# One-hot building for the node-table accumulation: from three engines with per-slot compares to one broadcast VectorE compare fed by a ScalarE copy

A Trainium2 kernel in raw Bass, reviewed for correctness before it was run.

## The reference

~~~python
import numpy as np
import jax
import jax.numpy as jnp
def _softmax(x, axis=-1):
    return jax.nn.softmax(x, axis=axis)
def _gelu(x):
    return jax.nn.gelu(x, approximate=True)
def _silu(x):
    return jax.nn.silu(x)
def _sigmoid(x):
    return jax.nn.sigmoid(x)
def _layernorm(x, axis=-1, eps=1e-05):
    m = jnp.mean(x, axis=axis, keepdims=True)
    v = jnp.var(x, axis=axis, keepdims=True)
    return (x - m) / jnp.sqrt(v + eps)
def _scatter_add(tgt, idx, src, axis=0):
    return tgt.at[idx].add(src)
def _segment_sum(src, seg, n):
    return jax.ops.segment_sum(src, seg, n)
kernel_name = 'mk_gnn_resnorm_d1_gnn_r8_c74cbb'
def setup_inputs(seed: int=0):
    np.random.seed(seed)
    _w = jnp.asarray
    def _rec_inputs():
        import jax
        import jax.numpy as jnp
        _gk = jax.random.key(seed)
        x = -0.0003713 + 1 * jax.random.normal(jax.random.fold_in(_gk, 1), (6250, 256), jnp.float32)
        src = jax.random.randint(jax.random.fold_in(_gk, 2), (100000,), 0, 6250, jnp.int32)
        dst = jnp.minimum((6250 * jax.random.uniform(jax.random.fold_in(_gk, 3), (100000,)) ** 2.0).astype(jnp.int32), 49999)
        _o = jnp.argsort(dst, stable=True)
        src = src[_o]
        dst = dst[_o]
        edge_attr_64 = 0.000189758 + 1.00013 * jax.random.normal(jax.random.fold_in(_gk, 12), (100000, 64), jnp.float32)
        return (x, src, dst, edge_attr_64)
    x, src, dst, edge_attr_64 = _rec_inputs()
    def _L0_gnn_setup():
        import jax, jax.numpy as jnp
        import numpy as np
        N_NODES = 6250
        N_EDGES = 100000
        NODE_IN = 256
        EDGE_OUT = 64
        GLOBAL_IN = 128
        NODE_OUT = 256
        HIDDEN = 512
        N_GRAPHS = 64
        key = jax.random.key(seed)
        ks = jax.random.split(key, 8)
        x = jax.random.normal(ks[0], (N_NODES, NODE_IN), dtype=jnp.float32)
        edge_index = jax.random.randint(ks[1], (2, N_EDGES), 0, N_NODES, dtype=jnp.int64)
        edge_attr = jax.random.normal(ks[2], (N_EDGES, EDGE_OUT), dtype=jnp.float32)
        u = jax.random.normal(ks[3], (N_GRAPHS, GLOBAL_IN), dtype=jnp.float32)
        batch = jnp.sort(jax.random.randint(ks[4], (N_NODES,), 0, N_GRAPHS, dtype=jnp.int64))
        in_dim = NODE_IN + EDGE_OUT + GLOBAL_IN
        b1s = 1.0 / np.sqrt(in_dim)
        b2s = 1.0 / np.sqrt(HIDDEN)
        W1 = jax.random.uniform(ks[5], (in_dim, HIDDEN), dtype=jnp.float32, minval=-b1s, maxval=b1s)
        b1 = jnp.zeros((HIDDEN,), dtype=jnp.float32)
        W2 = jax.random.uniform(ks[6], (HIDDEN, NODE_OUT), dtype=jnp.float32, minval=-b2s, maxval=b2s)
        b2 = jnp.zeros((NODE_OUT,), dtype=jnp.float32)
        return {'x': x, 'edge_index': edge_index, 'edge_attr': edge_attr, 'u': u, 'batch': batch, 'W1': W1, 'b1': b1, 'W2': W2, 'b2': b2}
    _L0_gnn_all = _L0_gnn_setup()
    _L0_gnn_in = {k: v for k, v in _L0_gnn_all.items() if k in ('u', 'W1', 'b1', 'W2', 'b2')}
    del _L0_gnn_all
    return {'x': x, 'src': src, 'dst': dst, 'edge_attr_64': edge_attr_64, 'L0_gnn_u': _L0_gnn_in['u'], 'L0_gnn_W1': _L0_gnn_in['W1'], 'L0_gnn_b1': _L0_gnn_in['b1'], 'L0_gnn_W2': _L0_gnn_in['W2'], 'L0_gnn_b2': _L0_gnn_in['b2']}
def reference(x, src, dst, edge_attr_64, L0_gnn_u, L0_gnn_W1, L0_gnn_b1, L0_gnn_W2, L0_gnn_b2):
    import jax
    import jax.numpy as jnp
    def _L0_gnn_ref(x, edge_index, edge_attr, u, batch, W1, b1, W2, b2):
        import jax, jax.numpy as jnp
        import numpy as np
        N_NODES = 6250
        N_EDGES = 100000
        NODE_IN = 256
        EDGE_OUT = 64
        GLOBAL_IN = 128
        NODE_OUT = 256
        HIDDEN = 512
        N_GRAPHS = 64
        n = x.shape[0]
        src = edge_index[0]
        sums = jax.ops.segment_sum(edge_attr, src, num_segments=n)
        counts = jax.ops.segment_sum(jnp.ones((edge_attr.shape[0],), edge_attr.dtype), src, num_segments=n)
        edge_attr_agg = sums / jnp.maximum(counts, 1.0)[:, None]
        u_expanded = u[batch]
        combined = jnp.concatenate([x, edge_attr_agg, u_expanded], axis=1)
        h = jax.nn.relu(combined @ W1 + b1)
        return h @ W2 + b2
    edge_index = jnp.stack([src, dst])
    batch0 = jnp.zeros((6250,), jnp.int32)
    x = _layernorm(x + _L0_gnn_ref(x, edge_index, edge_attr_64, L0_gnn_u, batch0, L0_gnn_W1, L0_gnn_b1, L0_gnn_W2, L0_gnn_b2), axis=-1)
    return x
_drawn_inputs = setup_inputs
def setup_inputs(seed=0):
    import zlib
    import numpy as np
    out = dict(_drawn_inputs(seed))
    spreads = {'L0_gnn_b1': (0.0, 0.1), 'L0_gnn_b2': (0.0, 0.1)}
    factors = {}
    for name, (base, spread) in spreads.items():
        noise = np.random.default_rng([zlib.crc32(name.encode()), seed]).standard_normal(out[name].shape)
        drawn = base * np.exp(spread * noise) if base else spread * noise
        out[name] = jnp.asarray(drawn.astype(out[name].dtype))
    for name, factor in factors.items():
        out[name] = (out[name] * factor).astype(out[name].dtype)
    return out
~~~

## The kernel before

This version passed the check below.

Parts that the change does not touch are left out, as marked.

~~~python
from contextlib import ExitStack
import concourse.bass as bass
from concourse import mybir
F32 = mybir.dt.float32
F32R = mybir.dt.float32r
BF16 = mybir.dt.bfloat16
I16 = mybir.dt.int16
I32 = mybir.dt.int32
U32 = mybir.dt.uint32
ALU = mybir.AluOpType
ACT = mybir.ActivationFunctionType
AX = mybir.AxisListType
P = 128
NODES, DIM = 6250, 256
EDGES, FEAT = 100000, 64
HID = 512
EPS = 1e-5
NP = 125
COLS = NODES // NP
BUCKETS = COLS // 2
ROW = FEAT + 1
XPART = 112
KX = DIM // P
KH = HID // P
FULL = EDGES // P
PART_ROWS = EDGES - FULL * P
BT = 4
CB = 4
CT = BT * CB
CHUNKS = -(-(FULL + 1) // CT)
TILES = CHUNKS * CT
BATCHES = CHUNKS * CB
HALF_T = CT // 2
GROUP = 5
SLOTS = GROUP
assert (BT * P + BUCKETS * (GROUP - 1)) // GROUP <= P
MOST_GROUPS = (BT * P + BUCKETS * (GROUP - 1)) // GROUP
PART = 3 * FEAT + 4
AUX = FEAT + 4
ONE, NODE = 3 * FEAT, 3 * FEAT + 2
GROW = SLOTS * PART
SUPERS = (BATCHES * MOST_GROUPS + BUCKETS * (P - 1)) // P
ZERO_SUPER = SUPERS
TRASH = (SUPERS + 1) * P
TRASH_SLOTS = CB
ZTRASH = TRASH + TRASH_SLOTS * P
SORT_ROWS = ZTRASH + BUCKETS * P
E1 = BUCKETS + 1
PAD = 16
SOON = 24
MAGIC = 12582912.0
FAR = 1.0e6
BIN = BUCKETS * CT
BANK_COLS = 512 // ROW
PAIR_BANKS = -(-BUCKETS // BANK_COLS)
BANKS = 2 * PAIR_BANKS
SUP_BUFS = 4
SUP_TURNS = SUPERS // SUP_BUFS
DVE_SLOTS = 3
POOL_SLOT = 3
ACT_SLOT = 4
TURN = 3
TURNS = CHUNKS // TURN
assert CHUNKS == TURNS * TURN + 1
X_PIECES = 8
X_PIECE = COLS * DIM // X_PIECES
B2_FROM, B2_TO = 12, 37
assert (B2_TO - B2_FROM) * 2 == COLS
STEPS = COLS // 2
PAIR = 10
PAIRS = STEPS // PAIR
NW = 2 * NP
def build(nc, x, src, attr, u, w1, b1, w2, b2, out):
    sorted_rows = nc.dram_tensor("sorted_rows", [SORT_ROWS, GROW], BF16, kind="Internal").ap()
    first_d = nc.dram_tensor("first_d", [BATCHES, E1], BF16, kind="Internal").ap()
    jump_d = nc.dram_tensor("jump_d", [BATCHES, E1], F32, kind="Internal").ap()
    where_d = nc.dram_tensor("where_d", [2, 2 * P], I32, kind="Internal").ap()
    src_main = src[0:FULL * P].rearrange("(p t) -> p t", p=P)
    attr_main = attr[0:FULL * P, :].rearrange("(p t) f -> p (t f)", p=P)
    x_v = x.rearrange("(p c) d -> p (c d)", p=NP)
# ... lines 81 to 83 left out
    with ctx:
        def sb(name, shape, dt=F32):
            return ctx.enter_context(nc.sbuf_tensor(name, shape, dt))
        def edge_sb(name, shape, dt=F32):
            return edge_ctx.enter_context(nc.sbuf_tensor(name, shape, dt))
        def pb(name, shape, dt=F32):
            return ctx.enter_context(nc.psum_tensor(name, shape, dt))
        def sem(name):
            return ctx.enter_context(nc.semaphore(name))
        ident = sb("ident", [P, P])
        b2_all = sb("b2_all", [P, DIM])
        eps_col = sb("eps_col", [P, 1])
        where_row = sb("where_row", [1, 2 * 2 * P], I32)
        node_of = sb("node_of", [P, 2 * P], I16)
        pre = sb("pre", [P, COLS * HID // P * NP])
        stats = sb("stats", [P, 2, 2, 6])
        mv = sb("mv", [P, 2, 2, 2])
        std = sb("std", [P, 2, 2])
        rstd = sb("rstd", [P, 2, 2])
        shift = sb("shift", [P, 2, 2])
        rcount = sb("rcount", [P, COLS])
        zeros = sb("zeros", [P, P], BF16)
        w1x = edge_sb("w1x", [P, KX, HID])
        xt = edge_sb("xt", [P, KX, NP])
        u_col = edge_sb("u_col", [P, 1])
        b1_col = edge_sb("b1_col", [P, KH])
        hid_bias = edge_sb("hid_bias", [P, KH])
        x_stage = [edge_sb(f"x_stage{a}", [P, DIM]) for a in range(TURN)]
        tri = edge_sb("tri", [P, P], BF16)
        tri_strict = edge_sb("tri_strict", [P, P], BF16)
        ones = edge_sb("ones", [P, P], BF16)
        group_size = edge_sb("group_size", [P, P], BF16)
        place_of = edge_sb("place_of", [P, SLOTS * P], I16)
        pos = edge_sb("pos", [P, TILES])
        picked = edge_sb("picked", [P, BATCHES])
# ... lines 119 to 125 left out
        aux = [edge_sb(f"aux{a}", [P, CT, AUX], BF16) for a in range(TURN)]
        perm = [edge_sb(f"perm{s}", [P, BT, SLOTS * P], BF16) for s in range(CB)]
        payload = [edge_sb(f"payload{s}", [P, GROW], BF16) for s in range(CB)]
        lane_i = edge_sb("lane_i", [P, 1], I32)
# ... lines 130 to 155 left out
        H_AT = (COLS * KH * NP * 4 - CHUNKS * BIN * 2) // 4
        in_bucket = pre[:, H_AT:COLS * KH * NP].bitcast(BF16)
        def early(at, n):
            return pre[:, at:at + n]
# ... lines 160 to 168 left out
        jumps = early(jumps_at, BATCHES * E1)
        assert jumps_at + BATCHES * E1 <= H_AT
        xs = sb("xs", [P, COLS * DIM])
        means = sb("means", [P, COLS * FEAT])
        z_both = sb("z", [P, 2 * 2 * DIM])
        z = [z_both[:, b * 2 * DIM:(b + 1) * 2 * DIM] for b in range(2)]
        w2_raw = z_both[:, :]
        w2r = [sb(f"w2_{part}", [P, KH * DIM], F32R) for part in ("high", "low")]
        w1er = [sb(f"w1e_{part}", [FEAT, HID], F32R) for part in ("high", "low")]
        aggt = [[sb(f"aggt{b}_{part}", [FEAT, NW], F32R) for part in ("high", "low")] for b in range(2)]
        w1e_raw = means[0:FEAT, 0:HID]
        h_ctx = ExitStack()
        sup = [h_ctx.enter_context(nc.sbuf_tensor(f"sup{k}", [P, SLOTS, PART], BF16)) for k in range(SUP_BUFS)]
        onehot = [h_ctx.enter_context(nc.sbuf_tensor(f"onehot{k}", [P, SLOTS, 2 * P], BF16)) for k in range(SUP_BUFS)]
        apart = [h_ctx.enter_context(nc.sbuf_tensor(f"apart{k}", [P, 2 * P], BF16)) for k in range(2)]
        h_ctx.close()
        h_r = [[sb(f"h{b}_{part}", [P, KH * NW], F32R) for part in ("high", "low")] for b in range(2)]
        place_in = [sup[k][:, :, NODE:NODE + 2].bitcast(F32) for k in range(SUP_BUFS)]
        ps = pb("ps", [P, 8 * 512])
        def bank(k, n=512, at=0):
            return ps[:, k * 512 + at:k * 512 + at + n]
        count_p = bank(0, BIN)
        before_p = bank(1, CB * BUCKETS).rearrange("p (s b) -> p s b", s=CB)
        total_p = bank(2, BUCKETS)
        slot_p = [[bank(3 * a + r // 2, PART, r % 2 * 256) for r in range(SLOTS)] for a in range(2)]
        slots_p = [ps[:, 3 * a * 512:3 * a * 512 + SLOTS * 256].rearrange("p (r w) -> p r w", w=256)[:, :, 0:PART]
                   for a in range(2)]
        xt_p = bank(6, KX * NP)
        rank_p = bank(6, BIN)
        bias_p = bank(7, KH)
# ... lines 199 to 203 left out
        s_fill = sem("s_fill")
        s_const = sem("s_const")
        s_clear = sem("s_clear")
        s_src = sem("s_src")
# ... lines 208 to 233 left out
        s_pos = sem("s_pos")
        s_perm = sem("s_perm")
        s_sorted = sem("s_sorted")
        s_pay = sem("s_pay")
        s_sent = [sem(f"s_sent{s}") for s in range(CB)]
        s_x = [sem(f"s_x{a}") for a in range(TURN)]
        s_xt_p = sem("s_xt_p")
        s_xt = sem("s_xt")
        s_pre_p = sem("s_pre_p")
        s_pre = sem("s_pre")
        s_sup = [sem(f"s_sup{k}") for k in range(SUP_BUFS)]
        s_hot_d = sem("s_hot_d")
        s_hot_p = sem("s_hot_p")
        s_hot_a = sem("s_hot_a")
        s_apart = sem("s_apart")
        s_added = sem("s_added")
        s_table = sem("s_table")
        s_xs = sem("s_xs")
        s_xb = sem("s_xb")
        s_own_act = sem("s_own_act")
        s_own_dve = sem("s_own_dve")
        s_own_pool = sem("s_own_pool")
        s_w2 = sem("s_w2")
        s_rc = sem("s_rc")
        s_agg = sem("s_agg")
        s_aggt_p = sem("s_aggt_p")
        s_aggt = sem("s_aggt")
        s_aggt_lo = sem("s_aggt_lo")
        s_h_p = sem("s_h_p")
        s_hsum = sem("s_hsum")
        s_h = sem("s_h")
        s_relu = sem("s_relu")
        s_h_lo = sem("s_h_lo")
        s_w_hi = sem("s_w_hi")
# ... lines 268 to 277 left out
        PSUM_FREE = 2
        PERM_FREE = CB
        SUP_FREE = SUP_BUFS
        block = ctx.enter_context(nc.Block())
        @block.sync
        def _(sp):
# ... lines 284 to 288 left out
            def load_attr(a, c):
                sp.dma_start(attr_buf[a][:, 0, :, :].rearrange("p t f -> p (t f)"),
                             attr_main[:, bass.ds(c * (CT * FEAT), CT * FEAT)]).then_inc(s_attr[a], 16)
            def load_x(a, c):
                for lo, hi in ((0, XPART), (XPART, NP)):
                    sp.dma_start(x_stage[a][lo:hi, :], x_v[lo:hi, bass.ds(c * DIM, DIM)]).then_inc(s_x[a], 16)
            for a in range(TURN):
                load_attr(a, a)
            sp.dma_start(w1u, w1[DIM + FEAT:DIM + FEAT + P, :]).then_inc(s_w, 16)
            with nc.allow_non_contiguous_dma(reason="a vector down the partitions"):
                sp.dma_start(u_col[:, :], u[0, :].rearrange("(p o) -> p o", o=1)).then_inc(s_w, 16)
                sp.dma_start(b1_col[:, :], b1.rearrange("(k p) -> p k", p=P)).then_inc(s_w, 16)
            sp.dma_start(w1x[:, :, :], w1[0:DIM, :].rearrange("(k p) n -> p k n", p=P)).then_inc(s_w, 16)
            sp.dma_start(b2_all[:, :], b2.partition_broadcast(P)).then_inc(s_w, 16)
            for a in range(TURN):
                load_x(a, a)
# ... lines 305 to 330 left out
            sp.wait_ge(s_where_out, 2 * 16)
            sp.dma_start(where_row[:, :], where_d.rearrange("w i -> (w i)").unsqueeze(0)).then_inc(s_where_in, 16)
            with sp.Fori(3, TURNS) as m:
                turn(m)
# ... lines 335 to 342 left out
            sp.wait_ge(s_where_in, 16)
            sp.wait_ge(s_pre, COLS + 1)
            sp.wait_ge(s_zero_super, 16)
            sp.wait_ge(s_zero_tail, 16 * BUCKETS)
            for s in range(CB):
                sp.wait_ge(s_sent[s], 16 * CHUNKS)
            row_regs = [sp.alloc_register(f"row_reg{k}") for k in range(SUP_BUFS)]
            def super_turn(m, count=SUP_BUFS):
                sp.load(row_regs[0:count], where_row[0:1, bass.ds(m * SUP_BUFS + 2 * P, count)])
                for k in range(count):
                    at = sp.snap(row_regs[k], min_val=0, max_val=ZERO_SUPER * P)
                    sp.wait_ge(s_added, m * SUP_BUFS + (k + 1))
                    sp.dma_start(sup[k][:, :, :].rearrange("p r w -> p (r w)"),
                                 sorted_rows[bass.ds(at, P), :]).then_inc(s_sup[k], 16)
            super_turn(0)
            with sp.Fori(1, X_PIECES + 1) as m:
                super_turn(m)
                for lo, hi in ((0, XPART), (XPART, NP)):
                    sp.dma_start(xs[lo:hi, bass.ds(m * X_PIECE - X_PIECE, X_PIECE)],
                                 x_v[lo:hi, bass.ds(m * X_PIECE - X_PIECE, X_PIECE)]).then_inc(s_xs, 16)
            sp.dma_start(w1e_raw, w1[DIM:DIM + FEAT, :]).then_inc(s_w2, 16)
            sp.dma_start(w2_raw.rearrange("p (k n) -> p k n", n=DIM), w2.rearrange("(k p) n -> p k n", p=P)
                         ).then_inc(s_w2, 16)
# ... lines 366 to 376 left out
            sp.wait_ge(s_store[1], 32 * (STEPS // 2 + 1))
        @block.gpsimd
        def _(pool):
            nc.gpsimd.memset(src_i[:, FULL:TILES], 0).then_inc(s_fill, 1)
            nc.gpsimd.memset(ones[:, :], 1.0).then_inc(s_const, 1)
            nc.gpsimd.memset(tri[:, :], 1.0).then_inc(s_const, 1)
            nc.gpsimd.memset(tri_strict[:, :], 1.0).then_inc(s_const, 1)
            nc.gpsimd.memset(ident[:, :], 0.0).then_inc(s_const, 1)
            pool.wait_ge(s_const, 4)
            nc.gpsimd.affine_select(out=tri[:, :], in_=tri[:, :], compare_op=ALU.is_ge, fill=0.0,
                                    base=0, pattern=[[1, P]], channel_multiplier=-1).then_inc(s_const, 1)
            nc.gpsimd.affine_select(out=tri_strict[:, :], in_=tri_strict[:, :], compare_op=ALU.is_ge, fill=0.0,
                                    base=-1, pattern=[[1, P]], channel_multiplier=-1).then_inc(s_const, 1)
            nc.gpsimd.affine_select(out=ident[:, :], in_=ident[:, :], compare_op=ALU.not_equal, fill=1.0,
                                    base=0, pattern=[[-1, P]], channel_multiplier=1).then_inc(s_const, 1)
            nc.gpsimd.memset(one_chunk[:, :], 0.0).then_inc(s_const, 1)
            pool.wait_ge(s_const, 8)
            nc.gpsimd.memset(one_chunk[:, CHUNKS - 1:CHUNKS], 1.0).then_inc(s_const, 1)
            nc.gpsimd.memset(group_size[:, :], 0.0).then_inc(s_const, 1)
            nc.gpsimd.memset(zeros[:, :], 0.0).then_inc(s_const, 1)
            nc.gpsimd.memset(eps_col[:, :], EPS).then_inc(s_const, 1)
            nc.gpsimd.iota(lane_i[:, :], pattern=[[0, 1]], base=0, channel_multiplier=1).then_inc(s_const, 1)
            nc.gpsimd.iota(trash_i[:, :].rearrange("p (a s) -> p a s", s=TRASH_SLOTS),
                           pattern=[[0, BATCHES // TRASH_SLOTS], [P, TRASH_SLOTS]], base=TRASH,
                           channel_multiplier=1).then_inc(s_const, 1)
            nc.gpsimd.iota(ztrash_i[:, :], pattern=[[P, BUCKETS]], base=ZTRASH, channel_multiplier=1).then_inc(s_const, 1)
            nc.gpsimd.iota(super_i[:, :], pattern=[[P, 2]], base=0, channel_multiplier=1).then_inc(s_const, 1)
            nc.gpsimd.iota(place_of[:, :].rearrange("p (r q) -> p r q", q=P), pattern=[[1, SLOTS], [GROUP, P]], base=1,
                           channel_multiplier=0).then_inc(s_const, 1)
            nc.gpsimd.iota(node_of[:, :], pattern=[[1, 2 * P]], base=1, channel_multiplier=0).then_inc(s_const, 1)
            nc.gpsimd.memset(zero_rows[:, :], 0.0).then_inc(s_clear, 1)
            pool.wait_ge(s_const, 18)
            nc.gpsimd.affine_select(out=group_size[:, :], in_=group_size[:, :], compare_op=ALU.not_equal, fill=float(GROUP),
                                    base=0, pattern=[[-1, P]], channel_multiplier=1).then_inc(s_clear, 1)
            for a in range(TURN):
                nc.gpsimd.memset(aux[a][:, :, FEAT:FEAT + 1], 1.0).then_inc(s_clear, 1)
                nc.gpsimd.memset(aux[a][:, :, FEAT + 1:FEAT + 3], 0.0).then_inc(s_clear, 1)
            zeroed = 0
            for n in range(BATCHES):
                s = n % CB
                if n == 0:
                    pool.wait_ge(s_idx, 1)
                if n == SOON:
                    pool.wait_ge(s_idx, 2)
                pool.wait_ge(s_pay, n + 1 + PSUM_FREE)
                pool.indirect_dma_start(
                    out=sorted_rows, out_offset=bass.IndirectOffsetOnAxis(ap=idx[:, n:n + 1], axis=0),
                    in_=payload[s][:, :], in_offset=None).then_inc(s_sent[s], 16)
                if n >= SOON and n % 6 == 0 and zeroed < BUCKETS:
                    if zeroed == 0:
                        pool.wait_ge(s_idx, 3)
                    pool.indirect_dma_start(
                        out=sorted_rows, out_offset=bass.IndirectOffsetOnAxis(ap=zidx[:, zeroed:zeroed + 1], axis=0),
                        in_=zero_rows[:, :], in_offset=None).then_inc(s_zero_tail, 16)
                    zeroed += 1
            assert zeroed == BUCKETS
            def super_turn(m, count=SUP_BUFS):
                for k in range(count):
                    pool.wait_ge(s_sup[k], m * 16 + 16)
                    pool.wait_ge(s_added, m * SUP_BUFS + (k + 1))
                    pool.sem_inc(s_own_pool, 1)
                    nc.gpsimd.tensor_scalar(onehot[k][:, POOL_SLOT, :], node_of[:, :], place_in[k][:, POOL_SLOT, :], None,
                                            ALU.is_equal).then_inc(s_hot_p, 1)
            with pool.Fori(0, B2_FROM) as m:
                super_turn(m)
            pool.wait_ge(s_xs, 2 * 16 * X_PIECES)
            with pool.Fori(B2_FROM, B2_TO) as m:
                super_turn(m)
                for c in range(2):
                    column_x = xs[0:NP, bass.ds(m * (2 * DIM) + (c - 2 * B2_FROM) * DIM, DIM)]
                    nc.gpsimd.tensor_tensor(column_x, column_x, b2_all[0:NP, :], ALU.add).then_inc(s_xb, 1)
            with pool.Fori(B2_TO, SUP_TURNS) as m:
                super_turn(m)
            super_turn(SUP_TURNS, SUPERS - SUP_TURNS * SUP_BUFS)
            def low_hidden(g, b):
                for c in range(2):
                    at, end = c * KH * NP, (c + 1) * KH * NP
                    pool.wait_ge(s_relu, g * 2 + c + 1)
                    nc.gpsimd.tensor_tensor(h_r[b][1][:, at:end], pre[:, g * KH * NW + at:g * KH * NW + end],
                                            h_r[b][0][:, at:end].bitcast(F32), ALU.subtract).then_inc(s_h_lo, 1)
            pool.sem_inc(s_h_lo, 4)
            for g in range(STEPS):
                low_hidden(g, g % 2)
        @block.scalar
        def _(act):
            act.sem_inc(s_pay, PSUM_FREE)
            def node_column(a, c):
                nc.scalar.copy(aux[a][:, :, AUX - 1:AUX], node_at[:, bass.ds(c * CT, CT)].unsqueeze(2)
                               ).then_inc(s_aux, 1)
            def evacuate(c, s, first=False):
                if not first:
                    act.wait_ge(s_sent[s], c * 16)
                act.wait_ge(s_sorted, c * CB + (s + 1 + PERM_FREE))
                nc.scalar.copy(payload[s][:, :].rearrange("p (r w) -> p r w", w=PART), slots_p[s % 2]).then_inc(s_pay, 1)
            def save_xt(d):
                act.wait_ge(s_xt_p, d + 1)
                act.wait_ge(s_pre_p, d + 1)
                nc.scalar.copy(xt[:, :, :], xt_p.rearrange("p (k n) -> p k n", n=NP)).then_inc(s_xt, 1)
            def save_pre(d):
                act.wait_ge(s_pre_p, d + 2)
                act.sem_inc(s_own_act, 1)
                for k in range(KH):
                    last = nc.scalar.activation(pre[:, bass.ds(d * (KH * NP) + k * NP, NP)], pre_p[:, k * NP:(k + 1) * NP],
                                                ACT.Identity, bias=hid_bias[:, k:k + 1])
                last.then_inc(s_pre, 1)
            def chunk(c, a, first=False, last=False):
# ... lines 483 to 490 left out
                evacuate(c, 3, first)
            act.sem_inc(s_pre_p, 1)
            act.wait_ge(s_node, 10)
            act.wait_ge(s_bias, 1)
            act.wait_ge(s_clear, 2 + 2 * TURN)
            node_column(0, 0)
            for a in range(TURN):
                chunk(a, a, first=(a == 0))
            with act.Fori(1, TURNS) as m:
                for a in range(TURN):
                    chunk(m * TURN + a, a)
            chunk(CHUNKS - 1, 0, last=True)
            for d in range(CHUNKS, COLS):
                save_pre(d - 1)
                save_xt(d)
            save_pre(COLS - 1)
            def super_turn(m, count=SUP_BUFS):
                for k in range(count):
                    act.wait_ge(s_sup[k], m * 16 + 16)
                    act.wait_ge(s_added, m * SUP_BUFS + (k + 1))
                    nc.scalar.activation(apart[k % 2][:, :], node_of[:, :], ACT.Abs, scale=-1.0,
                                         bias=place_in[k][:, ACT_SLOT, :]).then_inc(s_apart, 1)
                    act.wait_ge(s_apart, m * SUP_BUFS + (k + 1))
                    nc.scalar.activation(onehot[k][:, ACT_SLOT, :], apart[k % 2][:, :], ACT.Relu, scale=-1.0,
                                         bias=1.0).then_inc(s_hot_a, 1)
            with act.Fori(0, SUP_TURNS) as m:
                super_turn(m)
            super_turn(SUP_TURNS, SUPERS - SUP_TURNS * SUP_BUFS)
            act.wait_ge(s_w2, 2 * 16)
            nc.scalar.copy(w1er[0][:, :], w1e_raw).then_inc(s_w_hi, 1)
            nc.scalar.copy(w2r[0][:, :], w2_raw).then_inc(s_w_hi, 1)
            def save_aggt(g, b):
                act.wait_ge(s_aggt_p, g + (1 + PAIR))
                act.wait_ge(s_h_p, g + 1)
                nc.scalar.copy(aggt[b][0][:, :], aggt_p[b]).then_inc(s_aggt, 1)
            def relu(g, b):
                act.wait_ge(s_hsum, g * 2 + (2 + 4))
                act.wait_ge(s_y, g + 1)
                act.sem_inc(s_own_act, 1)
                nc.scalar.activation(h_r[b][0][:, :], pre[:, bass.ds(g * (KH * NW), KH * NW)], ACT.Relu).then_inc(s_h, 1)
                act.wait_ge(s_h, g + 1)
                act.sem_inc(s_own_act, 1)
                for c in range(2):
                    half = pre[:, bass.ds(g * (KH * NW) + c * (KH * NP), KH * NP)]
                    nc.scalar.activation(half, half, ACT.Relu).then_inc(s_relu, 1)
            def deviation(g, b):
                act.wait_ge(s_mv, g * 2 + 2)
                nc.scalar.activation(std[0:NP, b, :], mv[0:NP, b, :, 1], ACT.Sqrt,
                                     bias=eps_col[0:NP, :]).then_inc(s_std, 1)
            def normalize(g, b):
                act.wait_ge(s_shift, g + 1)
                for c in range(2):
                    nc.scalar.activation(z[b][0:NP, c * DIM:(c + 1) * DIM], z[b][0:NP, c * DIM:(c + 1) * DIM],
                                         ACT.Identity, scale=rstd[0:NP, b, c:c + 1],
                                         bias=shift[0:NP, b, c:c + 1]).then_inc(s_out, 1)
            def step(g, b, left=STEPS):
                deviation(g, b)
# ... lines 548 to 563 left out
        def _(pe):
            pe.sem_inc(s_sorted, PERM_FREE)
            pe.wait_ge(s_const, 18)
            pe.wait_ge(s_bucket, 2 + BUCKETS)
            for c in range(CHUNKS):
# ... lines 569 to 587 left out
            def rank(c):
# ... lines 589 to 596 left out
                nc.tensor.matmul(rows, group_size[0:CHUNKS, bass.ds(c, 1)].to_broadcast([CHUNKS, P]), begin,
                                 start=False, stop=True).then_inc(s_rank_p, 1)
            def transpose_x(d, m, a):
                pe.wait_ge(s_x[a], m * 32 + 32)
# ... lines 601 to 612 left out
            def sort_batch(c, a, s):
# ... lines 614 to 626 left out
                last.then_inc(s_sorted, 1)
            def chunk(c, m, a, ranks=True, last=False):
                pe.wait_ge(s_aux, c + 1)
                sort_batch(c, a, 0)
# ... lines 631 to 643 left out
            rank(1)
            pe.sem_inc(s_pre, 1)
            with pe.Fori(0, TURNS - 1) as m:
                for a in range(TURN):
                    chunk(m * TURN + a, m, a)
            for a in range(TURN):
                chunk((TURNS - 1) * TURN + a, TURNS - 1, a, ranks=(a < TURN - 1))
            chunk(CHUNKS - 1, TURNS, 0, ranks=False, last=True)
            for d in range(CHUNKS, COLS):
                transpose_x(d, d // TURN, d % TURN)
                first_layer_x(d)
            pe.wait_ge(s_pay, BATCHES + PSUM_FREE)
            pe.wait_ge(s_pre, COLS + 1)
            for k in range(BANKS):
                nc.tensor.matmul(table_p[k], zeros[:, :], zeros[:, 0:1].to_broadcast([P, table_p[k].shape[1]]),
                                 start=True, stop=False)
            pe.sem_inc(s_added, SUP_FREE)
            pe.wait_ge(s_where_in, 16)
            table_regs = [pe.alloc_register(f"table_reg{k}") for k in range(SUP_BUFS)]
            def super_turn(m, count=SUP_BUFS):
                pe.load(table_regs[0:count], where_row[0:1, bass.ds(m * SUP_BUFS, count)])
                at = [pe.snap(table_regs[k], min_val=0, max_val=(PAIR_BANKS - 1) * 1024 + (BANK_COLS - 1) * ROW)
                      for k in range(count)]
                for k in range(count):
                    pe.wait_ge(s_hot_d, m * SUP_BUFS + (k + 1))
                    pe.wait_ge(s_hot_p, m * SUP_BUFS + (k + 1))
                    pe.wait_ge(s_hot_a, m * SUP_BUFS + (k + 1))
                    for r in range(SLOTS):
                        for h in range(2):
                            nodes = onehot[k][:, r, h * P:(h + 1) * P]
                            nc.tensor.matmul(ps[:, bass.ds(at[k] + h * 512, ROW)], nodes, sup[k][:, r, 2 * FEAT:ONE + 1],
                                             start=False, stop=False)
                            nc.tensor.matmul(ps[:, bass.ds(at[k] + h * 512, FEAT)], nodes, sup[k][:, r, 0:FEAT],
                                             start=False, stop=False)
                            last = nc.tensor.matmul(ps[:, bass.ds(at[k] + h * 512, FEAT)], nodes,
                                                    sup[k][:, r, FEAT:2 * FEAT], start=False, stop=False)
                    last.then_inc(s_added, 1)
            with pe.Fori(0, SUP_TURNS) as m:
                super_turn(m)
            super_turn(SUP_TURNS, SUPERS - SUP_TURNS * SUP_BUFS)
            for k in range(BANKS):
                last = nc.tensor.matmul(table_p[k], zeros[:, :], zeros[:, 0:1].to_broadcast([P, table_p[k].shape[1]]),
                                        start=False, stop=True)
            last.then_inc(s_table, 1)
            pe.wait_ge(s_w_lo, 2)
            pe.wait_ge(s_agg, BANKS)
            pe.sem_inc(s_aggt_p, PAIR)
            pe.sem_inc(s_h_p, 2)
            pe.sem_inc(s_y, 2)
            def transpose_means(g, b):
                pe.wait_ge(s_aggt_lo, g + 1)
# ... lines 695 to 733 left out
        def _(dve):
# ... lines 735 to 742 left out
            dve.wait_ge(s_node, 2)
            nc.vector.tensor_scalar(work, src_f, 1.0 / COLS, -0.5 + 0.5 / COLS, ALU.mult, ALU.add).then_inc(s_node, 1)
            dve.wait_ge(s_node, 3)
            nc.vector.tensor_scalar(node_p, work, MAGIC, MAGIC, ALU.add, ALU.subtract).then_inc(s_node, 1)
            dve.wait_ge(s_node, 4)
            nc.vector.scalar_tensor_tensor(node_c, node_p, -float(COLS), src_f, ALU.mult, ALU.add).then_inc(s_node, 1)
            dve.wait_ge(s_node, 5)
            nc.vector.tensor_scalar(work, node_c, 0.5, -0.25, ALU.mult, ALU.add).then_inc(s_node, 1)
# ... lines 751 to 757 left out
            for b in range(BUCKETS):
                nc.vector.tensor_scalar(hots[:, :, b, :], bucket.rearrange("p (c t) -> p c t", t=CT), float(b), None,
                                        ALU.is_equal).then_inc(s_bucket, 1)
            nc.vector.scalar_tensor_tensor(work, src_f, -2.0, node_c, ALU.mult, ALU.add).then_inc(s_node, 1)
            dve.wait_ge(s_node, 8)
            nc.vector.scalar_tensor_tensor(work, work, float(P), node_p, ALU.mult, ALU.add).then_inc(s_node, 1)
            dve.wait_ge(s_node, 9)
            nc.vector.tensor_scalar(node_at[:, :], work, 1.0, None, ALU.add).then_inc(s_node, 1)
            def rest(h, a, loaded):
                dve.wait_ge(s_attr[a], loaded)
# ... lines 768 to 835 left out
            nc.vector.tensor_tensor(jump[0:CHUNKS, :, :], row_of[0:CHUNKS, :, 1:1 + E1], row_of[0:CHUNKS, :, 0:E1],
                                    ALU.subtract).then_inc(s_place, 1)
            dve.wait_ge(s_const, 18)
            nc.vector.tensor_copy(lane[:, 0:1], lane_i[:, :]).then_inc(s_pick, 1)
            nc.vector.tensor_scalar(lane[:, 1:2], lane_i[:, :], float(-P), None, ALU.add).then_inc(s_pick, 1)
            nc.vector.tensor_copy(trash[:, :], trash_i[:, :]).then_inc(s_pick, 1)
            nc.vector.tensor_copy(ztrash[:, :], ztrash_i[:, :]).then_inc(s_pick, 1)
# ... lines 843 to 857 left out
            def find_places(c, s):
# ... lines 859 to 863 left out
                last.then_inc(s_perm, 1)
            def chunk(c, a, loaded, look=None):
                ahead = (a + 1) % TURN
                find_places(c, 0)
# ... lines 868 to 906 left out
            nc.vector.tensor_scalar(where[:, 1, :], beyond[:, :], float(ZERO_SUPER), float(P), ALU.min,
                                    ALU.mult).then_inc(s_where, 1)
            nc.vector.tensor_scalar(column[:, :], bucket_at[:, :], float(BUCKETS - 1), None, ALU.min).then_inc(s_lookup, 1)
            dve.wait_ge(s_lookup, 9)
            nc.vector.tensor_scalar(bank_at[:, :], column[:, :], 1.0 / BANK_COLS, -0.5 + 0.5 / BANK_COLS, ALU.mult,
                                    ALU.add).then_inc(s_lookup, 1)
            dve.wait_ge(s_lookup, 10)
            nc.vector.tensor_scalar(bank_at[:, :], bank_at[:, :], MAGIC, MAGIC, ALU.add, ALU.subtract
                                    ).then_inc(s_lookup, 1)
            nc.vector.tensor_scalar(column[:, :], column[:, :], float(ROW), None, ALU.mult).then_inc(s_lookup, 1)
            dve.wait_ge(s_lookup, 12)
            nc.vector.scalar_tensor_tensor(where[:, 0, :], bank_at[:, :], float(1024 - BANK_COLS * ROW), column[:, :],
                                           ALU.mult, ALU.add).then_inc(s_where, 1)
            def turn(m):
                for a in range(TURN):
                    chunk(m * TURN + a, a, m * 16 + (16 if a < TURN - 1 else 32))
            with dve.Fori(1, TURNS - 1) as m:
                turn(m)
            chunk(CHUNKS - 4, 0, 16 * TURNS)
            chunk(CHUNKS - 3, 1, 16 * TURNS)
            chunk(CHUNKS - 2, 2, 16 * (TURNS + 2))
            chunk(CHUNKS - 1, 0, None)
            def super_turn(m, count=SUP_BUFS):
                for k in range(count):
                    dve.wait_ge(s_sup[k], m * 16 + 16)
                    dve.wait_ge(s_added, m * SUP_BUFS + (k + 1))
                    for r in range(DVE_SLOTS):
                        last = nc.vector.tensor_scalar(onehot[k][:, r, :], node_of[:, :], place_in[k][:, r, :], None,
                                                       ALU.is_equal)
                    last.then_inc(s_hot_d, 1)
            with dve.Fori(0, SUP_TURNS) as m:
                super_turn(m)
            super_turn(SUP_TURNS, SUPERS - SUP_TURNS * SUP_BUFS)
            dve.sem_inc(s_hsum, 4)
            dve.sem_inc(s_z, 4)
            dve.sem_inc(s_aggt_lo, 2)
            for b in range(2):
                dve.sem_inc(s_store[b], 32)
            for n, (low, whole, high) in enumerate(((w1er[1], w1e_raw, w1er[0]), (w2r[1], w2_raw, w2r[0]))):
                dve.wait_ge(s_w_hi, n + 1)
                nc.vector.tensor_tensor(low[:, :], whole, high[:, :].bitcast(F32), ALU.subtract).then_inc(s_w_lo, 1)
            dve.wait_ge(s_table, 1)
# ... lines 949 to 953 left out
            for k in range(BANKS):
                lo, hi, sums = table_bank(k)
                nc.vector.tensor_scalar(counts[:, k % 2, lo:hi].unsqueeze(2), sums[:, :, FEAT:ROW], 1.0, None, ALU.max
                                        ).then_inc(s_rc, 1)
            dve.wait_ge(s_rc, BANKS)
# ... lines 959 to 979 left out
            def moments(g, b, before):
# ... lines 981 to 987 left out
                for c in range(2):
                    nc.vector.bn_stats(stats[0:NP, b, c, :], z[b][0:NP, c * DIM:(c + 1) * DIM]).then_inc(s_stats, 1)
                dve.wait_ge(s_stats, g * 2 + 2)
                dve.sem_inc(s_own_dve, 1)
# ... lines 992 to 999 left out
            def step(m, s, left=STEPS):
# ... lines 1001 to 1006 left out
                finish_norm(g, s % 2)
            dve.wait_ge(s_xb, COLS)
            low_means(0, 0)
            low_means(1, 1)
# ... lines 1011 to 1018 left out
_INS = ["x", "src", "edge_attr_64", "L0_gnn_u", "L0_gnn_W1", "L0_gnn_b1", "L0_gnn_W2", "L0_gnn_b2"]
def kernel(**inputs):
# ... lines 1021 to 1026 left out
    for name in _INS:
        a = _np.ascontiguousarray(inputs[name])
        arrays[f"in_{name}"] = a
        args.append(nc.dram_tensor(f"in_{name}", a.shape, _mybir.dt.from_np(a.dtype), kind="ExternalInput").ap())
    out = nc.dram_tensor("out_0", (NODES, DIM), F32, kind="ExternalOutput").ap()
# ... lines 1032 to 1035 left out
~~~

## The change

The old version split the five one-hot slots of each super-row over VectorE, GpSimd and ScalarE, using fp32 pointer scalars taken from the payload. The new version lets ScalarE copy the five bf16 node numbers into a small `places` tile. VectorE then builds all slots with one bf16 `is_equal` against a widened `node_of`, with the slot index innermost and padded to six so that bf16 pairs stay packed. GpSimd is left with only the `b2` additions, and TensorE reads its stationary operand with a step of six.

~~~diff
--- before.py
+++ after.py
@@ -55,18 +55,14 @@
 PAIR_BANKS = -(-BUCKETS // BANK_COLS)
 BANKS = 2 * PAIR_BANKS
 SUP_BUFS = 4
 SUP_TURNS = SUPERS // SUP_BUFS
-DVE_SLOTS = 3
-POOL_SLOT = 3
-ACT_SLOT = 4
+HOT_SLOTS = SLOTS + 1
 TURN = 3
 TURNS = CHUNKS // TURN
 assert CHUNKS == TURNS * TURN + 1
 X_PIECES = 8
 X_PIECE = COLS * DIM // X_PIECES
-B2_FROM, B2_TO = 12, 37
-assert (B2_TO - B2_FROM) * 2 == COLS
 STEPS = COLS // 2
 PAIR = 10
 PAIRS = STEPS // PAIR
 NW = 2 * NP
@@ -93,9 +89,9 @@
         ident = sb("ident", [P, P])
         b2_all = sb("b2_all", [P, DIM])
         eps_col = sb("eps_col", [P, 1])
         where_row = sb("where_row", [1, 2 * 2 * P], I32)
-        node_of = sb("node_of", [P, 2 * P], I16)
+        node_of = sb("node_of", [P, 2 * P, HOT_SLOTS], BF16)
         pre = sb("pre", [P, COLS * HID // P * NP])
         stats = sb("stats", [P, 2, 2, 6])
         mv = sb("mv", [P, 2, 2, 2])
         std = sb("std", [P, 2, 2])
@@ -178,13 +174,12 @@
         aggt = [[sb(f"aggt{b}_{part}", [FEAT, NW], F32R) for part in ("high", "low")] for b in range(2)]
         w1e_raw = means[0:FEAT, 0:HID]
         h_ctx = ExitStack()
         sup = [h_ctx.enter_context(nc.sbuf_tensor(f"sup{k}", [P, SLOTS, PART], BF16)) for k in range(SUP_BUFS)]
-        onehot = [h_ctx.enter_context(nc.sbuf_tensor(f"onehot{k}", [P, SLOTS, 2 * P], BF16)) for k in range(SUP_BUFS)]
-        apart = [h_ctx.enter_context(nc.sbuf_tensor(f"apart{k}", [P, 2 * P], BF16)) for k in range(2)]
+        onehot = [h_ctx.enter_context(nc.sbuf_tensor(f"onehot{k}", [P, 2 * P, HOT_SLOTS], BF16)) for k in range(SUP_BUFS)]
+        places = [h_ctx.enter_context(nc.sbuf_tensor(f"places{k}", [P, HOT_SLOTS], BF16)) for k in range(SUP_BUFS)]
         h_ctx.close()
         h_r = [[sb(f"h{b}_{part}", [P, KH * NW], F32R) for part in ("high", "low")] for b in range(2)]
-        place_in = [sup[k][:, :, NODE:NODE + 2].bitcast(F32) for k in range(SUP_BUFS)]
         ps = pb("ps", [P, 8 * 512])
         def bank(k, n=512, at=0):
             return ps[:, k * 512 + at:k * 512 + at + n]
         count_p = bank(0, BIN)
@@ -242,18 +237,15 @@
         s_pre_p = sem("s_pre_p")
         s_pre = sem("s_pre")
         s_sup = [sem(f"s_sup{k}") for k in range(SUP_BUFS)]
         s_hot_d = sem("s_hot_d")
-        s_hot_p = sem("s_hot_p")
-        s_hot_a = sem("s_hot_a")
-        s_apart = sem("s_apart")
+        s_places = sem("s_places")
         s_added = sem("s_added")
         s_table = sem("s_table")
         s_xs = sem("s_xs")
         s_xb = sem("s_xb")
         s_own_act = sem("s_own_act")
         s_own_dve = sem("s_own_dve")
-        s_own_pool = sem("s_own_pool")
         s_w2 = sem("s_w2")
         s_rc = sem("s_rc")
         s_agg = sem("s_agg")
         s_aggt_p = sem("s_aggt_p")
@@ -402,9 +394,10 @@
             nc.gpsimd.iota(ztrash_i[:, :], pattern=[[P, BUCKETS]], base=ZTRASH, channel_multiplier=1).then_inc(s_const, 1)
             nc.gpsimd.iota(super_i[:, :], pattern=[[P, 2]], base=0, channel_multiplier=1).then_inc(s_const, 1)
             nc.gpsimd.iota(place_of[:, :].rearrange("p (r q) -> p r q", q=P), pattern=[[1, SLOTS], [GROUP, P]], base=1,
                            channel_multiplier=0).then_inc(s_const, 1)
-            nc.gpsimd.iota(node_of[:, :], pattern=[[1, 2 * P]], base=1, channel_multiplier=0).then_inc(s_const, 1)
+            nc.gpsimd.iota(node_of[:, :, :], pattern=[[1, 2 * P], [0, HOT_SLOTS]], base=1, channel_multiplier=0,
+                           allow_small_or_imprecise_dtypes=True).then_inc(s_const, 1)
             nc.gpsimd.memset(zero_rows[:, :], 0.0).then_inc(s_clear, 1)
             pool.wait_ge(s_const, 18)
             nc.gpsimd.affine_select(out=group_size[:, :], in_=group_size[:, :], compare_op=ALU.not_equal, fill=float(GROUP),
                                     base=0, pattern=[[-1, P]], channel_multiplier=1).then_inc(s_clear, 1)
@@ -429,26 +422,12 @@
                         out=sorted_rows, out_offset=bass.IndirectOffsetOnAxis(ap=zidx[:, zeroed:zeroed + 1], axis=0),
                         in_=zero_rows[:, :], in_offset=None).then_inc(s_zero_tail, 16)
                     zeroed += 1
             assert zeroed == BUCKETS
-            def super_turn(m, count=SUP_BUFS):
-                for k in range(count):
-                    pool.wait_ge(s_sup[k], m * 16 + 16)
-                    pool.wait_ge(s_added, m * SUP_BUFS + (k + 1))
-                    pool.sem_inc(s_own_pool, 1)
-                    nc.gpsimd.tensor_scalar(onehot[k][:, POOL_SLOT, :], node_of[:, :], place_in[k][:, POOL_SLOT, :], None,
-                                            ALU.is_equal).then_inc(s_hot_p, 1)
-            with pool.Fori(0, B2_FROM) as m:
-                super_turn(m)
             pool.wait_ge(s_xs, 2 * 16 * X_PIECES)
-            with pool.Fori(B2_FROM, B2_TO) as m:
-                super_turn(m)
-                for c in range(2):
-                    column_x = xs[0:NP, bass.ds(m * (2 * DIM) + (c - 2 * B2_FROM) * DIM, DIM)]
-                    nc.gpsimd.tensor_tensor(column_x, column_x, b2_all[0:NP, :], ALU.add).then_inc(s_xb, 1)
-            with pool.Fori(B2_TO, SUP_TURNS) as m:
-                super_turn(m)
-            super_turn(SUP_TURNS, SUPERS - SUP_TURNS * SUP_BUFS)
+            for c in range(COLS):
+                column_x = xs[0:NP, c * DIM:(c + 1) * DIM]
+                nc.gpsimd.tensor_tensor(column_x, column_x, b2_all[0:NP, :], ALU.add).then_inc(s_xb, 1)
             def low_hidden(g, b):
                 for c in range(2):
                     at, end = c * KH * NP, (c + 1) * KH * NP
                     pool.wait_ge(s_relu, g * 2 + c + 1)
@@ -503,17 +482,16 @@
             for d in range(CHUNKS, COLS):
                 save_pre(d - 1)
                 save_xt(d)
             save_pre(COLS - 1)
+            for k in range(SUP_BUFS):
+                act.wait_ge(s_sup[k], 16)
+                nc.scalar.activation(places[k][:, :], node_of[:, 0, :], ACT.Copy, scale=0.0).then_inc(s_places, 1)
             def super_turn(m, count=SUP_BUFS):
                 for k in range(count):
                     act.wait_ge(s_sup[k], m * 16 + 16)
-                    act.wait_ge(s_added, m * SUP_BUFS + (k + 1))
-                    nc.scalar.activation(apart[k % 2][:, :], node_of[:, :], ACT.Abs, scale=-1.0,
-                                         bias=place_in[k][:, ACT_SLOT, :]).then_inc(s_apart, 1)
-                    act.wait_ge(s_apart, m * SUP_BUFS + (k + 1))
-                    nc.scalar.activation(onehot[k][:, ACT_SLOT, :], apart[k % 2][:, :], ACT.Relu, scale=-1.0,
-                                         bias=1.0).then_inc(s_hot_a, 1)
+                    act.wait_ge(s_hot_d, m * SUP_BUFS + (k + 1))
+                    nc.scalar.copy(places[k][:, 0:SLOTS].unsqueeze(2), sup[k][:, :, PART - 1:PART]).then_inc(s_places, 1)
             with act.Fori(0, SUP_TURNS) as m:
                 super_turn(m)
             super_turn(SUP_TURNS, SUPERS - SUP_TURNS * SUP_BUFS)
             act.wait_ge(s_w2, 2 * 16)
@@ -664,14 +642,12 @@
                 pe.load(table_regs[0:count], where_row[0:1, bass.ds(m * SUP_BUFS, count)])
                 at = [pe.snap(table_regs[k], min_val=0, max_val=(PAIR_BANKS - 1) * 1024 + (BANK_COLS - 1) * ROW)
                       for k in range(count)]
                 for k in range(count):
-                    pe.wait_ge(s_hot_d, m * SUP_BUFS + (k + 1))
-                    pe.wait_ge(s_hot_p, m * SUP_BUFS + (k + 1))
-                    pe.wait_ge(s_hot_a, m * SUP_BUFS + (k + 1))
+                    pe.wait_ge(s_hot_d, m * SUP_BUFS + (k + 1 + SUP_BUFS))
                     for r in range(SLOTS):
                         for h in range(2):
-                            nodes = onehot[k][:, r, h * P:(h + 1) * P]
+                            nodes = onehot[k][:, h * P:(h + 1) * P, r]
                             nc.tensor.matmul(ps[:, bass.ds(at[k] + h * 512, ROW)], nodes, sup[k][:, r, 2 * FEAT:ONE + 1],
                                              start=False, stop=False)
                             nc.tensor.matmul(ps[:, bass.ds(at[k] + h * 512, FEAT)], nodes, sup[k][:, r, 0:FEAT],
                                              start=False, stop=False)
@@ -927,14 +903,14 @@
             chunk(CHUNKS - 2, 2, 16 * (TURNS + 2))
             chunk(CHUNKS - 1, 0, None)
             def super_turn(m, count=SUP_BUFS):
                 for k in range(count):
-                    dve.wait_ge(s_sup[k], m * 16 + 16)
+                    dve.wait_ge(s_places, m * SUP_BUFS + (k + 1 + SUP_BUFS))
                     dve.wait_ge(s_added, m * SUP_BUFS + (k + 1))
-                    for r in range(DVE_SLOTS):
-                        last = nc.vector.tensor_scalar(onehot[k][:, r, :], node_of[:, :], place_in[k][:, r, :], None,
-                                                       ALU.is_equal)
-                    last.then_inc(s_hot_d, 1)
+                    nc.vector.tensor_tensor(onehot[k][:, :, :], node_of[:, :, :],
+                                            places[k][:, :].unsqueeze(1).to_broadcast([P, 2 * P, HOT_SLOTS]),
+                                            ALU.is_equal).then_inc(s_hot_d, 1)
+            dve.sem_inc(s_hot_d, SUP_BUFS)
             with dve.Fori(0, SUP_TURNS) as m:
                 super_turn(m)
             super_turn(SUP_TURNS, SUPERS - SUP_TURNS * SUP_BUFS)
             dve.sem_inc(s_hsum, 4)
~~~

## The check

The check is the build for the chip, then a run in the instruction-level simulator with its race detector on. The run must end, and the outputs must be finite and agree with the reference within bounds. The ways it can end:

A. it passes
B. a data race: two accesses to the same memory (SBUF, PSUM or DRAM) that nothing orders, a PSUM bank conflict among them
C. a semaphore race: a wait that different increments can meet, or an increment or clear that is not ordered with a wait and can change what the wait sees
D. deadlock or hang: instructions wait on each other for ever, whether the build finds the cycle, the simulator stops, or the run times out
E. NaN or inf turns up in an output or on the way
F. wrong values: finite, but they differ from the reference by more than the check allows
G. a read of memory that was never written or still holds another tile's data, or an access out of bounds
H. the build refuses the kernel: no space, an operand or instruction that the hardware rules do not allow, or a check of the builder such as low-precision accumulation
I. the chip stops the program with an error

## The review, before the run

**Values and layout.** `AUX - 1` is 67 and the aux block starts at column 128, so the node number is at column 195, which is `PART - 1`. It is the high half of the old fp32 view, whose low half was zero. Node numbers stay at or below 256, so bf16 is exact in `places` and `node_of`. Empty slots hold 0 and match nothing. The padded sixth slot is set to 0 and never multiplied, because TensorE loops over `range(SLOTS)`. `onehot[k][:, h * P:(h + 1) * P, r]` is a plain strided operand.

**Semaphore counts.** There are 211 supers: 52 turns of four, then three.
- `s_hot_d` starts at 4 and ends at 215. The last TensorE wait is 52·4+3+4 = 215.
- `s_places` receives four initial and 211 copy increments, 215 in all. The last VectorE wait is 215.
- `s_xb` receives 50 increments, and VectorE waits for `COLS` = 50.
- ScalarE's `s_hot_d >= n+1` means super n−4 has been compared, so reuse of `places[k]` is safe from n = 4 on.
- No cycle appears. TensorE's initial `s_added` credits release the first four loads, and `dve.sem_inc(s_hot_d, SUP_BUFS)` releases the first four copies.

**Buffer reuse.**
- `onehot[k]` is guarded by VectorE's wait on `s_added`.
- `sup[k]` is reloaded after `s_added`, which follows ScalarE's read through `s_places` and `s_hot_d`.
- `onehot0` and `onehot1` overlay edge-phase memory. The `s_sup` waits put them after SP's waits on `s_sent`, `s_pre` and the zero-row semaphores.
- `h_r` later overlays the `sup` buffers, `onehot0`, `onehot1` and the start of `onehot2`, after `s_table`.
- `node_of` is ordered before ScalarE through `s_clear >= 8`, whose later increments follow GpSimd's `s_const >= 18`.
- The `xs` additions wait for all 256 of `s_xs` and touch disjoint columns.

**Space.** `node_of` grows by 2560 bytes per partition and the `h_ctx` group by about 1150. The visible late-phase allocations total about 212,224 bytes. The SBUF page of the Trainium skill gives about 208 KiB usable, or 212,992. It fits narrowly. The edge-phase total also grows by 2560 bytes and cannot be fully summed from the shown lines.

**Least trusted place: the initial fill of `places`.** ScalarE runs `nc.scalar.activation(places[k][:, :], node_of[:, 0, :], ACT.Copy, scale=0.0)` for four buffers. It then enters turn 0, where `nc.scalar.copy(places[k][:, 0:SLOTS].unsqueeze(2), ...)` rewrites columns 0 to 4 of the same bytes.

Between the two writes ScalarE waits on `s_sup[k] >= 16`, already met before the fill. It also waits on `s_hot_d >= k+1`, which VectorE's bare `sem_inc` of 4 meets. That `sem_inc` follows nothing on ScalarE from the fills on. The fill increments `s_places`, but ScalarE never waits on `s_places`. For supers 0 to 3 only program order on one engine separates the two writes.

The surrounding code does not rely on program order there. GpSimd places `pool.wait_ge(s_const, 8)` between the two memsets of `one_chunk`, a pure write-after-write. `relu` places `act.wait_ge(s_h, g + 1)` before ScalarE overwrites what its previous instruction read. The removed code waited on `s_apart` for ScalarE's own output.

TensorE does accumulate into PSUM with no self-wait, so some same-engine exemption exists. Nothing shown extends it to ScalarE writes in SBUF. Filling only column 5, or waiting for `s_places >= SUP_BUFS` before the first copy, would close the gap.

On an in-order engine the values would probably still be right, so the detector would speak rather than the comparison. The main doubt is whether it exempts ordered writes of one engine.

Chances: A 41%, B 44%, C 2%, D 1%, E 1%, F 2%, G 2%, H 6%, I 1%.

Forecast: B.

## The result

The version failed with a data race.

~~~text
RaceCondition: Single-core race (core 0)
WRITE(places0) without proper synchronization with prior op WRITE(places0) which is Activation instruction #496, but this WRITE is only synchronized with Activation instructions through #495.
Prior Instruction I-1871 : ACT Activation wait:S[s_sup0]>=16 out=[dt.bfloat16@places0_set:[[6, 128], [1, 6]]] in=[dt.bfloat16@node_of_set:[[1536, 128], [1, 6]], 0, 0, 0] func=ActivationFunctionType.Copy  update:S[s_places]++1
Current Instruction I-1893 : ACT TensorCopy wait:S[s_hot_d]>=R[Activation_tmp_1890] out=[dt.bfloat16@places0_set:[[6, 128], [1, 5]]] in=[dt.bfloat16@sup0_set+195:[[980, 128], [196, 5]]]  update:S[s_places]++1
~~~

## The repair

A later version passed the same check. Against the failing version:

~~~diff
--- before.py
+++ after.py
@@ -485,18 +485,19 @@
             save_pre(COLS - 1)
             for k in range(SUP_BUFS):
                 act.wait_ge(s_sup[k], 16)
                 nc.scalar.activation(places[k][:, :], node_of[:, 0, :], ACT.Copy, scale=0.0).then_inc(s_places, 1)
             def super_turn(m, count=SUP_BUFS):
                 for k in range(count):
                     act.wait_ge(s_sup[k], m * 16 + 16)
                     act.wait_ge(s_hot_d, m * SUP_BUFS + (k + 1))
                     nc.scalar.copy(places[k][:, 0:SLOTS].unsqueeze(2), sup[k][:, :, PART - 1:PART]).then_inc(s_places, 1)
+            act.wait_ge(s_places, SUP_BUFS)
             with act.Fori(0, SUP_TURNS) as m:
                 super_turn(m)
             super_turn(SUP_TURNS, SUPERS - SUP_TURNS * SUP_BUFS)
             act.wait_ge(s_w2, 2 * 16)
             nc.scalar.copy(w1er[0][:, :], w1e_raw).then_inc(s_w_hi, 1)
             nc.scalar.copy(w2r[0][:, :], w2_raw).then_inc(s_w_hi, 1)
             def save_aggt(g, b):
                 act.wait_ge(s_aggt_p, g + (1 + PAIR))
                 act.wait_ge(s_h_p, g + 1)
~~~

## Why

The fault is a pair of ScalarE writes to the same bytes with no completed wait between them. The first is the fill, `nc.scalar.activation(places[k][:, :], node_of[:, 0, :], ACT.Copy, scale=0.0)`, which writes all six columns of each `places` buffer. The second is the first trip's `nc.scalar.copy(places[k][:, 0:SLOTS].unsqueeze(2), ...)`, which writes columns 0 to 4 again.

The message names this pair. The prior write covers `[1, 6]` of `places0` and reads `node_of`. The current write covers `[1, 5]` and reads `sup0_set+195`, where 195 is `PART - 1`. Both are on ACT and both update `s_places`.

For k = 0 and m = 0 the copy stands behind two waits, and neither covers the fill.
- `act.wait_ge(s_sup[k], m * 16 + 16)` asks for 16, which the fill itself already waited for. That load was issued by SP with no dependence on the fill.
- `act.wait_ge(s_hot_d, m * SUP_BUFS + (k + 1))` asks for 1. `dve.sem_inc(s_hot_d, SUP_BUFS)` supplies 4 before VectorE has waited for any fill, so it carries no order from the fill.

The fill does raise `s_places`, but in the failing version only VectorE waits on that semaphore.

The phrase "only synchronized with Activation instructions through #495" fits this. SP waits for `s_pre >= COLS + 1` before it loads any super, and that count is complete only after ScalarE's last `save_pre`. The `s_sup` wait therefore orders the copy after that instruction, which stands directly before the fills. That #495 is this instruction is an inference from code order; the message does not name it.

Later trips do not have the gap. With n = m·4 + k, the copy of super n ≥ 4 needs `s_hot_d >= n + 1`, which includes the compare of super n − 4. That compare waited for `s_places >= n + 1`, which covers the earlier copy into the same buffer. By the same reading `places1` to `places3` share the fault on their first copy; the message shows only `places0`.

The repair is one line, `act.wait_ge(s_places, SUP_BUFS)`, placed after the fills and before the loop. `s_places` starts at 0, and no copy has run there, so only the four fills can bring it to 4. ScalarE then starts its first copy after all four fills have completed. This is a true order by completion, so it cures the fault and does not merely silence the check. It cannot block: the fills need only the first four loads, which TensorE's initial `s_added` credits release. All other lines of the repair diff are context, and the repaired version passed the check.

Because the repair is that single line, the layout, the `node_of` dtype, the step-of-six operand, the space and the other semaphore counts were not at fault under this check. The evidence does not settle whether the failing version's values would have been right. It also does not show whether filling only column 5 would have passed; that is not run.

## On a chip

This is not settled by anything shown. The PSUM page of the Trainium skill calls ScalarE's queue strict FIFO, and three more fills stand between the fill of `places0` and its first copy, so the writes would probably land in order; the VectorE page, however, reports stale same-engine reads without a semaphore, which concerns reads after writes rather than this case. If a fill did land after the copy and before VectorE's compare read the buffer, those slots would become 0, match no node, and drop edge sums and counts from the first four supers (not run).

## The review in hindsight

The review was right, and it named the exact pair of writes. The deciding step was to ask where each wait before the first copy gets its value: `s_sup` was "already met before the fill", and `s_hot_d` was met by a bare `sem_inc` that "follows nothing on ScalarE from the fills on". It then refused to count program order as order, pointing to `pool.wait_ge(s_const, 8)` between the two memsets of `one_chunk`, a write-after-write on one engine that the passing kernel guards. One of the two cures it offered, waiting for `s_places >= SUP_BUFS` before the first copy, is the repair.

The chances, 44% against 41% for a pass, left much weight on an exemption for same-engine SBUF writes. The only support the review named for that was TensorE's PSUM accumulation, while the guarded memsets spoke against it.

## What to carry to other kernels

When a start-up fill is added before a loop that rewrites the same buffer on the same engine, look for a wait on the fill's own completion before the first rewrite; the race detector here did not accept program order on ScalarE. Check the first trip apart from the steady state, since credits given by a bare `sem_inc` can satisfy a wait without ordering the fill before it. If the fill already raises a semaphore, check whether the rewriting engine waits for its full count before the loop, and whether anything else could bring the semaphore to that count first; here one such wait was the whole change between the failing and the passing run.
